# A change to a kernel

A Trainium2 kernel in raw Bass. Each change is traced through the code before it is run; then its result is given, and at the end why.

## The inputs

The reference program's inputs, by name, type and shape:

~~~text
x: float32 [4, 512, 128]
ctx_1024: float32 [4, 77, 128]
mask_1xSxS2_ff0: float32 [1, 512, 77]
L0_attn_wq: float32 [128, 128]
L0_attn_bq: float32 [128]
L0_attn_wk: float32 [128, 128]
L0_attn_bk: float32 [128]
L0_attn_wv: float32 [128, 128]
L0_attn_bv: float32 [128]
L0_attn_wo: float32 [128, 128]
L0_attn_bo: float32 [128]
L0_xattn_Wq: float32 [128, 128]
L0_xattn_bq: float32 [128]
L0_xattn_Wk: float32 [128, 128]
L0_xattn_bk: float32 [128]
L0_xattn_Wv: float32 [128, 128]
L0_xattn_bv: float32 [128]
L0_xattn_Wo: float32 [128, 128]
L0_xattn_bo: float32 [128]
L0_ffn_gate_w: float32 [128, 8]
L0_ffn_gate_b: float32 [8]
L0_ffn_w1: float32 [8, 128, 1024]
L0_ffn_b1: float32 [8, 1024]
L0_ffn_w2: float32 [8, 512, 128]
L0_ffn_b2: float32 [8, 128]
L1_attn_wq: float32 [128, 128]
L1_attn_bq: float32 [128]
L1_attn_wk: float32 [128, 128]
L1_attn_bk: float32 [128]
L1_attn_wv: float32 [128, 128]
L1_attn_bv: float32 [128]
L1_attn_wo: float32 [128, 128]
L1_attn_bo: float32 [128]
L1_xattn_kernel_q: float32 [128, 128]
L1_xattn_bias_q: float32 [128]
L1_xattn_kernel_k: float32 [128, 128]
L1_xattn_bias_k: float32 [128]
L1_xattn_kernel_v: float32 [128, 128]
L1_xattn_bias_v: float32 [128]
L1_ffn_w1: float32 [512, 128]
L1_ffn_conv_w: float32 [512, 1, 3]
L1_ffn_conv_b: float32 [512]
L1_ffn_w2: float32 [128, 512]
~~~

## The kernel

This version passes the check below. Parts that the changes do not touch are left out, as marked.

~~~python
from contextlib import ExitStack
import math
import numpy as np
import concourse.bass as bass
from concourse import mybir
from concourse.alu_op_type import AluOpType as ALU
ACT = mybir.ActivationFunctionType
AX = mybir.AxisListType
F32 = mybir.dt.float32
BF16 = mybir.dt.bfloat16
I32 = mybir.dt.int32
U32 = mybir.dt.uint32
P = 128
NB, S, D = 4, 512, 128
QT = S // P
NT = NB * QT
NH, HD = 16, 8
SC = 77
HG = 4
UNITS = NH // HG
UN = UNITS * NB
TERMS = 6
RUNS = 3
GR = 8
HR = HD * GR
SHIFT = 2
NE, FF = 8, 512
FC = FF // P
W_PIECES = NE + NE // 2
MT = 2 * NT + NE
CODED = 4
ROUND = 1.5 * 2 ** 23
VW = 32
EPS = 1e-5
FREE = 1
MASKED = -1e30
Q_RUNS = ((0, 3, 0, True), (3, 2, 1, True), (5, 1, 2, True))
K_RUNS = ((0, 3, 0, False), (3, 2, 0, False), (5, 1, 0, False))
def wait(e, sem, value):
    if isinstance(value, int) and value <= 0:
        return
    e.wait_ge(sem, value)
SLOT_DMAS = 2
TURNS = 3
class Attention:
    def __init__(self, name, ln, order, keys, causal):
        self.name, self.ln, self.order, self.keys, self.causal = name, ln, order, keys, causal
        self.kt = -(-keys // P)
        self.kp = min(keys, P)
        self.first = UN * order
        def item(q, n_q, h, n_h, n):
            return range(q, q + n_q), range(h, h + 2 * n_h - 1, 2), n
        if keys < P:
            self.items = [item(q, 2, j, 2, keys) for j in (1, 0) for q in range(0, QT, 2)]
        elif causal:
            self.items = [item(0, 1, 1, 2, P), item(1, 1, 1, 2, 2 * P), item(0, 1, 0, 2, P),
                          item(2, 1, 1, 1, 3 * P), item(2, 1, 0, 1, 3 * P), item(1, 1, 0, 2, 2 * P),
                          item(2, 1, 3, 1, 3 * P), item(3, 1, 1, 1, 4 * P), item(2, 1, 2, 1, 3 * P),
                          item(3, 1, 3, 1, 4 * P), item(3, 1, 0, 1, 4 * P), item(3, 1, 2, 1, 4 * P)]
        else:
            self.items = [item(q, 1, h, 1, keys) for q in range(QT) for h in (1, 3, 0, 2)]
    def first_query(self, kt):
        return kt * P if self.causal else 0
A0, X0, A1 = Attention("A0", 0, 0, S, True), Attention("X0", 1, 1, SC, False), Attention("A1", 3, 2, S, False)
ATTS = (A0, X0, A1)
class Layer:
    def __init__(self, ln):
        self.ln = ln
X1, F1 = Layer(4), Layer(5)
LAST_NORMS = ((X1, 0), (F1, 0), (X1, 1), (F1, 1), (X1, 2), (X1, 3), (F1, 2), (F1, 3))
def norm_number(ln, b):
    return 4 * ln + b if ln < X1.ln else 4 * X1.ln + [(a.ln, k) for a, k in LAST_NORMS].index((ln, b))
def norm_ahead(ln, b, apart):
    n = norm_number(ln, b)
    same = [k for k in range(n) if (k in LAST_F1) == (ln == F1.ln)]
    same = [k for k in same if ln == F1.ln or apart == 1 or k % 2 == n % 2]
    return same[-1] if same else None
LAST_F1 = [norm_number(F1.ln, b) for b in range(NB)]
STREAMS = (range(0, 2 * UN), range(2 * UN, 3 * UN))
def layer(g):
    return ATTS[g // UN]
def batch(g):
    return g % UN // UNITS
def last_of_stream(g):
    return (2 if g < 2 * UN else 3) * UN - 1
def chunk_at(g):
# ... lines 87 to 100 stand in the diff
    if g == X0.first:
        return None
    return u if u >= 0 and last_of_stream(u) == last_of_stream(g) else None
def beside_units():
    w = {(2, "a"): ("k", X0, 0), (3, "a"): ("v", X0, 0)}
    for b in range(NB - 1):
        w |= {(4 * b + 4, "c"): ("merge", A0, b), (4 * b + 5, "a"): ("proj", A0, b),
              (4 * b + 7, "b"): ("turn", X0, b), (4 * b + 7, "c"): ("q", X0, b)}
    w |= {(18, "a"): ("merge", A0, 3), (19, "a"): ("proj", A0, 3), (21, "a"): ("turn", X0, 3), (22, "a"): ("q", X0, 3)}
    for b, g in enumerate((23, 26, 30)):
        w |= {(g, "a"): ("merge", X0, b), (g + 1, "a"): ("proj", X0, b)}
    w |= {(32, "a"): ("q", A1, 2), (32, "c"): ("k", A1, 2), (33, "a"): ("v", A1, 2), (35, "b"): ("turn", A1, 3),
          (35, "c"): ("q", A1, 3), (36, "a"): ("k", A1, 3), (37, "c"): ("v", A1, 3)}
    for b in range(NB - 1):
        w |= {(36 + 4 * b, "c"): ("merge", A1, b), (37 + 4 * b, "a"): ("proj", A1, b)}
    w |= {(34, "a"): ("cross_k", X1, 0), (34, "c"): ("cross_v", X1, 0)}
    for b in range(NB - 1):
        w |= {(38 + 4 * b, "c"): ("turn", X1, b), (39 + 4 * b, "a"): ("cross_q", X1, b),
              (39 + 4 * b, "b"): ("cross_score", X1, b)}
    for b in range(NB - 2):
        w |= {(40 + 4 * b, "a"): ("cross_turn", X1, b), (40 + 4 * b, "b"): ("cross_out", X1, b),
              (43 + 4 * b, "c"): ("turn", F1, b)}
    return w
BESIDE = beside_units()
EXP_IN = {(39 + 4 * b, "c"): b for b in range(NB - 1)}
MOMENTS_IN = {5: (X0, 0), 9: (X0, 1), 13: (X0, 2), 19: (X0, 3), 33: (A1, 3), 37: (X1, 0), 40: (F1, 0), 41: (X1, 1),
              44: (F1, 1), 45: (X1, 2)}
NORM_IN = {6: (X0, 0), 10: (X0, 1), 14: (X0, 2), 20: (X0, 3), 34: (A1, 3), 38: (X1, 0), 41: (F1, 0), 42: (X1, 1),
           45: (F1, 1), 46: (X1, 2)}
INTEGERS_IN = {42: 0, 46: 1}
SPLIT_IN = {3: (X0, 0, 1), 8: (X0, 0, 0), 12: (X0, 1, 0), 16: (X0, 2, 0), 23: (X0, 3, 0),
            33: (A1, 2, 0), 34: (A1, 2, 1), 36: (A1, 3, 0), 37: (A1, 3, 1)}
def split_number(a, b, z):
    if a is X0:
        return 2 * NB + (0 if z else 1 + b)
    return (0 if a is A0 else 3 * NB + 1) + 2 * b + z
def qf_read_by(a, b, z):
    if a is X0 or b == 0:
        return split_number(a, b, 0 if a is A1 else z)
    return split_number(a, b - 1, z) + 1
def stacked_by(a, b, z):
    if z == 0:
        return 16 * RUNS * (NB * a.order + b + 1)
    return 16 * RUNS * (b + 1 if a is A0 else NB + 1 if a is X0 else NB + 2 + b)
def build(nc, d, out):
    es = ExitStack()
    with es:
        def sb(name, shape, dt=F32):
            return es.enter_context(nc.sbuf_tensor(name, shape, dt))
        def ps(name, shape, dt=F32):
            return es.enter_context(nc.psum_tensor(name, shape, dt))
        def sem(name):
            return es.enter_context(nc.semaphore(name))
        s = {n: sem(f"att_{n}") for n in """up_in up_dve up_act part1 rest part2 part3 roped
            stacked_q stacked_k values neg_hi neg scores probs masked pv pv_out reciprocal biased""".split()}
        s["filled"] = [sem(f"filled{i}") for i in range(TURNS)]
        s["emptied"] = [sem(f"emptied{i}") for i in range(TURNS)]
        s["slot"] = [sem(f"slot{i}") for i in range(UNITS)]
        s["shifted"] = [sem(f"shifted{i}") for i in range(UNITS)]
        chunk0 = [chunk_at(g) for g in range(3 * UN + 1)]
        xs = sb("x_sb", [P, NT, D])
        stats = sb("stats", [P, QT, 6])
        mv = sb("mv", [P, QT, 2])
        var = sb("var", [P, QT])
        rstd = sb("rstd", [P, QT])
        mhalf = sb("mhalf", [P, QT])
        xn = sb("xn", [P, QT, D])
        xnT = sb("xnT", [P, 2, S])
        ident = sb("ident", [P, P])
        identb = sb("identb", [P, P], BF16)
        ones_row = sb("ones_row", [1, P])
        pair_q, even_q = sb("pair_q", [P, 2 * P], BF16), sb("even_q", [P, 2 * P], BF16)
        behind_pair, behind_even = sb("behind_pair", [P, 2 * P], BF16), sb("behind_even", [P, 2 * P], BF16)
        parts = sb("parts", [P, 2, 3, S], BF16)
        rest = sb("rest", [P, 2, S])
        vraw = sb("vraw", [P, NT, D])
        vx = sb("vx", [P, NB, D])
        stk = sb("stk", [P, UNITS, 2, 2, S], BF16)
        fill = sb("fill", [P, 2, S], BF16)
        vsl = sb("vsl", [P, UNITS, QT, HG, VW])
# ... lines 181 to 206 left out
        before = sb("before", [P, P], BF16)
# ... lines 208 to 406 left out
        def max_pe(e, g, m):
            a, slot = layer(g), g % UNITS
            tiles, hs, keys = a.items[m]
            if m == 0:
                e.wait_ge(s["slot"][slot], 16 * SLOT_DMAS * (g // UNITS + 1))
            bank = take_bank(e, (g, m))
            at = 0
            for qt in tiles:
                for h in hs:
                    j, pp = heads(h)
                    r = rows_of(j)
                    o = bank[:, at:at + keys]
                    at += keys
                    mm = e.matmul(o, stk[r, slot, 0, pp, qt * P:(qt + 1) * P], stk[r, slot, 1, pp, 0:keys],
                                  start=True, stop=not a.causal)
                    if a.causal:
                        o = o[:, qt * P:(qt + 1) * P]
                        e.matmul(o, half(pair_q, j), half(behind_pair, j), start=False, stop=False)
                        mm = e.matmul(o, half(even_q, j), half(behind_even, j), start=False, stop=True)
            mm.then_inc(is_filled((g, m)), 1)
        def max_dve(e, g, m):
            a = layer(g)
            tiles, hs, keys = a.items[m]
            k = len(tiles) * len(hs)
            if m == 0:
                wait(e, s["neg"], g - 1)
            e.wait_ge(*filled((g, m)))
            o = mx[:, g % 2, hs.start % 2, hs.start // 2:hs.start // 2 + len(hs), tiles.start:tiles.stop]
            e.tensor_reduce(o.rearrange("p h q -> p q h"),
                            bank_of((g, m))[:, 0:k * keys].rearrange("p (q h k) -> p q h k", q=len(tiles), h=len(hs)),
                            AX.X, ALU.max, negate=True).then_inc(is_emptied((g, m)), 1)
        def neg_pool(e, g):
            for m in range(len(layer(g).items) - TURNS, len(layer(g).items)):
                e.wait_ge(*emptied((g, m)))
            if g > 1:
                e.wait_ge(*filled(("turn", g - 2)))
            src = mx[:, g % 2].rearrange("p j h q -> p j (h q)")
            of = neg[:, g % 2].rearrange("p j c h q -> p j c (h q)")
            e.tensor_copy(of[:, :, 0], src).then_inc(s["neg_hi"], 1)
            e.wait_ge(s["neg_hi"], g + 1)
            e.tensor_tensor(of[:, :, 1], src, of[:, :, 0], ALU.subtract).then_inc(s["neg"], 1)
        def turn_pe(e, g):
            e.wait_ge(s["neg"], g + 1)
            bank = take_bank(e, ("turn", g))
            e.transpose(bank[:].bitcast(BF16)[0:8 * QT, 0:P], neg[:, g % 2].rearrange("p j c h q -> p (j c h q)"),
                        identb[:]).then_inc(is_filled(("turn", g)), 1)
        def turn_dve(e, g):
            e.wait_ge(*filled(("turn", g)))
            if g > 1:
                e.wait_ge(s["shifted"][(g - 2) % UNITS], 16 * ((g - 2) // UNITS + 1))
            e.tensor_copy(negT[:, g % 2, :], bank_of(("turn", g))[:].bitcast(BF16)[0:8 * QT, 0:P])\
                .then_inc(is_emptied(("turn", g)), 1)
# ... lines 459 to 462 left out
        def load_sp(e, g):
            a, slot, b = layer(g), g % UNITS, batch(g)
# ... lines 465 to 479 left out
        def values_pool(e, g):
            a, slot, b = layer(g), g % UNITS, batch(g)
# ... lines 482 to 500 left out
        def scores_pe(e, g, kt, i):
            a, slot, j, pp = layer(g), g % UNITS, i // 2, i % 2
            if kt == 0 and i == 0:
                e.wait_ge(s["shifted"][slot], 16 * (g // UNITS + 1))
            q0 = a.first_query(kt)
            if pp == 0:
                wait(e, s["probs"], 2 * (chunk0[g] + kt - 1) + j + 1)
            r = rows_of(j)
            mm = e.matmul(bank_st[j][0:a.kp, pp, 0:S - q0], stk[r, slot, 1, pp, kt * P:kt * P + a.kp],
# ... lines 510 to 512 left out
        def probs_of(g, kt):
            return (kt if layer(g).kt > 1 else g) % 2
        def exp_act(e, g, kt, j):
            a = layer(g)
            n = S - a.first_query(kt)
            e.wait_ge(s["scores"], 2 * (chunk0[g] + kt) + j + 1)
            if j == 0:
                wait(e, s["pv"], chunk0[g] + kt - 1)
            e.activation(probs[0:a.kp, probs_of(g, kt), j:HG:2, 0:n], bank_st[j][0:a.kp, :, 0:n], ACT.Exp,
                         scale=1 / math.sqrt(HD)).then_inc(s["probs"], 1)
        def mask_pool(e, g, kt, j):
            n = 2 * (chunk0[g] + kt) + j
            e.wait_ge(s["probs"], n + 1)
            o = probs[:, probs_of(g, kt), j:HG:2, 0:P]
            e.affine_select(out=o, in_=o, compare_op=ALU.is_ge, fill=0.0, base=0, pattern=[[0, 2], [1, P]],
                            channel_multiplier=-1).then_inc(s["masked"], 1)
        def pv_pe(e, g, kt):
            a, slot = layer(g), g % UNITS
            n = chunk0[g] + kt
            q0 = a.first_query(kt)
            if kt == 0:
# ... lines 534 to 536 left out
            for h in range(HG):
                mm = e.matmul(bank_pv[VW * h:VW * (h + 1), q0:S], vsl[0:a.kp, slot, kt, h, :],
                              probs[0:a.kp, probs_of(g, kt), h, 0:S - q0], start=(kt == 0), stop=(kt == a.kt - 1),
                              skip_group_check=True)
            mm.then_inc(s["pv"], 1)
        def last_pv_pe(e, g):
            pv_pe(e, g, layer(g).kt - 1)
# ... lines 544 to 691 left out
                e.dma_start(to[:, first:first + rows, :], src).then_inc(s["stacked_k" if z else "stacked_q"], 16)
        def beside_pe(e, g, place, part):
            task, a, b = BESIDE.get((g, place), (None, None, None))
            if task == "turn" and part == 0:
                norm_pe(e, a.ln, b)
            elif task == "q":
                stage_q_pe(e, a, b, 0, part)
            elif task == "k":
                stage_q_pe(e, a, b, 1, part)
            elif task == "v":
                stage_v_pe(e, a, b, part)
            elif task == "merge" and part == 0:
                merge_pe(e, a, b)
            elif task == "proj":
                proj_pe(e, a, b, part)
            elif task == "cross_k" and part == 0:
                cross_k_pe(e)
            elif task == "cross_v" and part == 0:
                cross_v_pe(e)
            elif task == "cross_q" and part == 0:
                cross_q_pe(e, b)
            elif task == "cross_score" and part == 0:
                cross_score_pe(e, b)
            elif task == "cross_turn" and part == 0:
                cross_turn_pe(e, b)
            elif task == "cross_out" and part == 0:
                cross_out_pe(e, b)
        def beside_act(e, g, place):
            task, a, b = BESIDE.get((g, place), (None, None, None))
            if task == "turn":
                norm_act(e, a.ln, b)
            elif task == "q":
                stage_q_act(e, a, b, 0)
            elif task == "k":
                stage_q_act(e, a, b, 1)
            elif task == "v":
                stage_v_act(e, a, b)
            elif task == "merge":
                merge_act(e, a, b)
            elif task == "cross_k":
                cross_k_act(e)
            elif task == "cross_q":
                cross_q_act(e, b)
            elif task == "cross_turn":
                cross_turn_act(e, b)
            elif task == "cross_out":
                cross_out_act(e, b)
            if (g, place) in EXP_IN:
                cross_exp_act(e, EXP_IN[(g, place)])
        def beside_dve(e, g, place):
            task, a, b = BESIDE.get((g, place), (None, None, None))
            if task == "proj":
                proj_dve(e, a, b)
            elif task == "cross_v":
                cross_v_dve(e)
            elif task == "cross_score":
                cross_score_dve(e, b)
            elif task == "cross_turn":
                cross_sum_dve(e, b)
        def beside_pool(e, g, step):
            if g in NORM_IN:
                a, b = NORM_IN[g]
                if step == 0:
                    norm_pool(e, a.ln, b)
                elif step == 1:
                    normalise(e, a.ln, b)
                elif step == 2 and a in ATTS:
                    bias_pool(e, a, b)
            if g in INTEGERS_IN and step == 2:
                integers_of(e, INTEGERS_IN[g])
            if BESIDE.get((g, "b"), (None,))[0] == "cross_out" and step == 3:
                cross_add_pool(e, BESIDE[(g, "b")][2])
            if g in SPLIT_IN:
                split_pool(e, *SPLIT_IN[g], step)
            if g == 1 and step == 3:
                parts_pool(e)
        def unit_pe(e, g):
            a, u = layer(g), finished_in(g)
            first = g == STREAMS[0].start or g == STREAMS[1].start
            for c in range(a.kt):
# ... lines 772 to 785 stand in the diff
                            finish_pe(e, u)
                        if c == 3:
                            beside_pe(e, g, "c", 0)
                    if i == 3:
                        if c:
                            pv_pe(e, g, c - 1)
# ... lines 792 to 797 stand in the diff
                            beside_pe(e, g, "b", 0)
                        if c == 3:
                            beside_pe(e, g, "c", 1)
            if a is X0:
                if g == X0.first:
                    turn_pe(e, g + 1)
                last_pv_pe(e, g - 1)
                if u is not None:
                    finish_pe(e, u)
                beside_pe(e, g, "a", 0)
                beside_pe(e, g, "a", 1)
                if g + 2 <= last_of_stream(g):
                    turn_pe(e, g + 2)
        def unit_dve(e, g):
            a, u = layer(g), finished_in(g)
            for c in range(a.kt):
# ... lines 814 to 822 stand in the diff
                            finish_dve(e, u)
                if a is not X0 and c != 2:
                    beside_dve(e, g, "abbc"[c])
                if c == 2 and g in INTEGERS_IN:
                    scales_dve(e, INTEGERS_IN[g])
            if a is X0:
                if g == X0.first:
                    turn_dve(e, g + 1)
                if u is not None:
                    finish_dve(e, u)
                beside_dve(e, g, "a")
                if g + 2 <= last_of_stream(g):
                    turn_dve(e, g + 2)
            if g in MOMENTS_IN:
                after, b = MOMENTS_IN[g]
                if after is A1:
                    combine_dve(e, 2, b)
                moments_dve(e, after.ln, b)
        def turned_in(g):
            return [g + 1] if g < last_of_stream(g) else []
        def unit_act(e, g):
            a = layer(g)
            first = g == STREAMS[0].start or g == STREAMS[1].start
            for c in range(a.kt):
                exp_act(e, g, c, 0)
                exp_act(e, g, c, 1)
                if c == 0:
                    if not first:
                        pv_out_act(e, g - 1)
                    beside_act(e, g, "a")
                if c == 1:
                    beside_act(e, g, "b")
                if c == 3:
                    beside_act(e, g, "c")
        def unit_pool(e, g):
            a = layer(g)
            for c in range(a.kt):
                if a.causal:
                    mask_pool(e, g, c, 0)
# ... lines 862 to 868 stand in the diff
            if a.kt == 1:
                for step in range(4):
                    beside_pool(e, g, step)
        def unit_sp(e, g):
            if UNITS <= g % (2 * UN) + 3 and g + 3 <= last_of_stream(g):
                load_sp(e, g + 3)
            if layer(g) is not X0 or g == X0.first:
                for t in turned_in(g):
                    shift_sp(e, t)
            if layer(g) is X0 and g + 2 <= last_of_stream(g):
                shift_sp(e, g + 2)
            if g - 1 in SPLIT_IN:
                stack_dma(e, *SPLIT_IN[g - 1])
            if g == 0:
                parts_in_dma(e)
            if g == 1:
                fill_dma(e, X0)
            if 2 <= g < 2 + len(fills_of(A1)):
                dst, src = fills_of(A1)[g - 2]
                e.dma_start(dst, src).then_inc(s_filled, 16)
            for dst, src in later[2 * g:2 * g + 2]:
                e.dma_start(dst, src).then_inc(s_later, 16)
            if g < W_PIECES:
                weights_sp(e, g)
            if g == W_PIECES:
                parts_out_sp(e)
            if g == W_PIECES + 1:
                e.wait_ge(m["zeroed"], 1)
                e.dma_start(scr_xn.rearrange("(t p) d -> p t d", p=P), zero[:].unsqueeze(1).to_broadcast([P, MT, D]))\
                    .then_inc(s_zero, 16)
        def end_pe(e, g):
            last_pv_pe(e, g)
            if layer(g) is X0:
                finish_pe(e, g - 1)
            finish_pe(e, g)
            merge_pe(e, layer(g), NB - 1)
            for part in range(2):
                proj_pe(e, layer(g), NB - 1, part)
            for i in range(TURNS):
                e.wait_ge(s["emptied"][i], jobs[i])
        def end_act(e, g):
            pv_out_act(e, g)
            merge_act(e, layer(g), NB - 1)
        def end_dve(e, g):
            if layer(g) is X0:
                finish_dve(e, g - 1)
            finish_dve(e, g)
            proj_dve(e, layer(g), NB - 1)
        up_banks = [bank_st[0][:, 0], bank_st[0][:, 1], bank_st[1][:, 0], bank_st[1][:, 1]]
        def roped(z):
            return probs[:, 1, z]
        def stage0_pe(e, b):
            x, w = turned_x(e, 0, b), wts["A0"]
            for i, t in enumerate((w["wq"], wsw[0], w["wk"], wsw[1])):
                wait(e, s["up_dve"], 4 * (b - 1) + i + 1)
                e.matmul(up_banks[i], t[:], x, start=True, stop=True).then_inc(s["up_in"], 1)
            wait(e, s["up_act"], b)
            for j in range(QT):
                i = e.matmul(bank_pv[:, j * D:(j + 1) * D], x[:, j * P:(j + 1) * P], w["wv"][:], start=True, stop=True)
            i.then_inc(s["up_in"], 1)
            xnT_free[b] = (s["up_in"], 5 * (b + 1))
        def stage0_dve(e, b):
            for z in range(2):
                e.wait_ge(s["up_in"], 5 * b + 2 * z + 1)
                wait(e, s["roped"], 2 * (b - 1) + z + 1)
                e.scalar_tensor_tensor(probs[:, 0, z], up_banks[2 * z], wts["A0"]["bk" if z else "bq"][:], cos_sin[:, 0],
                                       ALU.add, ALU.mult).then_inc(s["up_dve"], 1)
                e.wait_ge(s["up_in"], 5 * b + 2 * z + 2)
                e.scalar_tensor_tensor(probs[:, 0, 2 + z], up_banks[2 * z + 1], bsw[z][:], cos_sin[:, 1],
                                       ALU.add, ALU.mult).then_inc(s["up_dve"], 1)
        def rest0_dve(e, b):
            for z in range(2):
                n = 2 * b + z
                e.wait_ge(s["part1"], n + 1)
                wait(e, s["part3"], n - 1)
                e.tensor_tensor(rest[:, z], roped(z), parts[:, z, 0], ALU.subtract).then_inc(s["rest"], 1)
        def roped_pool(e, b):
            for z in range(2):
                e.wait_ge(s["up_dve"], 4 * b + 2 * z + 2)
                wait(e, s["rest"], 2 * (b - 1) + z + 1)
# ... lines 949 to 999 left out
        def all_maxima_pe(e, g):
            for k in range(len(layer(g).items)):
                max_pe(e, g, k)
        def all_maxima_dve(e, g):
            for k in range(len(layer(g).items)):
                max_dve(e, g, k)
        def first_stream_pe(e):
# ... lines 1007 to 1014 left out
            all_maxima_pe(e, 0)
            stage0_pe(e, 3)
            turn_pe(e, 0)
            all_maxima_pe(e, 1)
            e.wait_ge(s["rest"], 2 * NB)
            e.wait_ge(s["up_act"], NB)
            e.wait_ge(s_out_w, 16 * len(out_loads))
            e.wait_ge(s_soon, 16 * len(soon))
            for g in STREAMS[0]:
                unit_pe(e, g)
            end_pe(e, STREAMS[0][-1])
        def first_stream_dve(e):
            moments_dve(e, 0, 0)
            normed_dve(e, 0, 0)
            moments_dve(e, 0, 1)
            normed_dve(e, 0, 1)
            e.wait_ge(s_w, 16 * len(loads))
            stage0_dve(e, 0)
            moments_dve(e, 0, 2)
            rest0_dve(e, 0)
            normed_dve(e, 0, 2)
            stage0_dve(e, 1)
            moments_dve(e, 0, 3)
            rest0_dve(e, 1)
            normed_dve(e, 0, 3)
            stage0_dve(e, 2)
            rest0_dve(e, 2)
            all_maxima_dve(e, 0)
            stage0_dve(e, 3)
            turn_dve(e, 0)
            rest0_dve(e, 3)
            all_maxima_dve(e, 1)
            for g in STREAMS[0]:
                unit_dve(e, g)
            end_dve(e, STREAMS[0][-1])
        def first_stream_act(e):
            norm_act(e, 0, 0)
            norm_act(e, 0, 1)
            stage0_act(e, 0)
            norm_act(e, 0, 2)
            stage0_act(e, 1)
            norm_act(e, 0, 3)
            stage0_act(e, 2)
            stage0_act(e, 3)
            for g in STREAMS[0]:
                unit_act(e, g)
            end_act(e, STREAMS[0][-1])
        def first_stream_pool(e):
            norm_pool(e, 0, 0)
            norm_pool(e, 0, 1)
            e.memset(vsl[:], 0.0).then_inc(s_padded, 1)
            e.wait_ge(s_padded, 1)
            e.memset(vsl[:, :, :, :, HD:HD + 1], 1.0).then_inc(s_padded, 1)
            e.wait_ge(s_padded, 2)
            for b in range(NB):
                roped_pool(e, b)
                if b + 2 < NB:
                    norm_pool(e, 0, b + 2)
                part3_pool(e, b)
                bias_pool(e, A0, b)
                if b == 0:
                    values_pool(e, 0)
                if b == 2:
                    neg_pool(e, 0)
            neg_pool(e, 1)
            for g in STREAMS[0]:
                unit_pool(e, g)
        def first_stream_sp(e):
            for b in range(NB):
                if b == NB - 1:
                    shift_sp(e, 0)
                for z in range(2):
                    stack_dma(e, A0, b, z)
                if b == 0:
                    e.wait_ge(s_filled0, 16 * len(fills_of(A0)))
                    for g in range(UNITS):
                        load_sp(e, g)
            for g in STREAMS[0]:
                unit_sp(e, g)
        def second_stream_pe(e):
            norm_pe(e, A1.ln, 0)
            stage1_pe(e, 0)
            norm_pe(e, A1.ln, 1)
            stage1_pe(e, 1)
# ... lines 1099 to 1105 stand in the diff
            last_layers_pe(e)
        def second_stream_dve(e):
            combine_dve(e, 2, 0)
            moments_dve(e, A1.ln, 0)
            normalise(e, A1.ln, 0)
            split1_dve(e, 0)
            combine_dve(e, 2, 1)
            moments_dve(e, A1.ln, 1)
            normalise(e, A1.ln, 1)
            combine_dve(e, 2, 2)
            moments_dve(e, A1.ln, 2)
            all_maxima_dve(e, 32)
# ... lines 1118 to 1124 stand in the diff
        def second_stream_act(e):
            norm_act(e, A1.ln, 0)
            stage1_act(e, 0)
            stack_dma(e, A1, 0, 1)
            norm_act(e, A1.ln, 1)
            stage1_act(e, 1)
            norm_act(e, A1.ln, 2)
            for g in STREAMS[1]:
                unit_act(e, g)
            last_layers_act(e)
        def second_stream_pool(e):
            fetch_pool(e, range(0, 6))
            norm_pool(e, A1.ln, 0)
            fetch_pool(e, range(6, 11))
            norm_pool(e, A1.ln, 1)
            fetch_pool(e, range(11, 14))
            norm_pool(e, A1.ln, 2)
            fetch_pool(e, range(14, NT))
            values_pool(e, 32)
# ... lines 1144 to 1150 stand in the diff
            i.then_inc(f["ends"], 1)
            for g in STREAMS[1]:
                unit_pool(e, g)
            last_layers_pool(e)
        def second_stream_sp(e):
            stack_dma(e, A1, 0, 0)
            for g in range(32, 36):
                load_sp(e, g)
            shift_sp(e, 32)
            for z in range(2):
                stack_dma(e, A1, 1, z)
            for g in STREAMS[1]:
                unit_sp(e, g)
        m = {n: sem(f"M0_{n}") for n in """gate_proj logits top top_at top_f picked routed kept sum_in
            rank count floor cum base place tile_le tile_f tile_e
            diff expo plus recip gates zeroed scattered xT xT_out hidden silu act actT actT_out y_in y_out
            weighed""".split()}
        m |= {n: [sem(f"M0_{n}{i}") for i in range(2)] for n in ("tile_in", "stored")}
        m["got"] = [sem(f"M0_got{i}") for i in range(NB)]
        def moe_dve(e, ln):
            def work(b):
                e.wait_ge(m["gate_proj"], b + 1)
                e.tensor_copy(lg[:], bank_max[0][:, 0:QT * NE].rearrange("p (q n) -> p q n", q=QT))\
                    .then_inc(m["logits"], 1)
                e.wait_ge(m["logits"], FREE + b + 1)
                take_wait(e)
                for j in range(QT):
                    e.max(top[:, j, :], lg[:, j, :]).then_inc(m["top"], 1)
                e.wait_ge(m["top"], QT * (b + 1))
                take_wait(e)
                for j in range(QT):
                    e.max_index(top_at[:, j, :], top[:, j, :], lg[:, j, :]).then_inc(m["top_at"], 1)
                e.tensor_copy(top_v[:, bass.ds(4 * b, QT), :], top[:, :, 0:2])
                e.wait_ge(m["top_at"], QT * (b + 1))
                e.tensor_copy(top_f[:], top_at[:, :, 0:2]).then_inc(m["top_f"], 1)
                e.wait_ge(m["top_f"], b + 1)
                for k in range(2):
                    e.tensor_tensor(picked[:, k, bass.ds(4 * b, QT), :],
                                    iota_e[:].unsqueeze(1).to_broadcast([P, QT, NE]),
                                    top_f[:, :, k].unsqueeze(2).to_broadcast([P, QT, NE]),
                                    ALU.is_equal).then_inc(m["picked"], 1)
                e.wait_ge(m["picked"], 2 * (b + 1))
                e.tensor_tensor(routed[:, bass.ds(4 * b, QT), :], picked[:, 0, bass.ds(4 * b, QT), :],
                                picked[:, 1, bass.ds(4 * b, QT), :], ALU.add).then_inc(m["routed"], 1)
            paced_dve(e, ln, lambda b: None, work, kept=True)
            e.wait_ge(m["routed"], NB)
            with nc.allow_low_precision("sums of up to 16 ones"):
                e.tensor_reduce(routed_sum[:], routed[:].rearrange("p t n -> p n t"), AX.X, ALU.add)\
                    .then_inc(m["sum_in"], 1)
            e.tensor_tensor(gate_t[:, 0], top_v[:, :, 1], top_v[:, :, 0], ALU.subtract).then_inc(m["diff"], 1)
            e.wait_ge(m["count"], 1)
            e.tensor_scalar(small["count"][:], bank_max[1][:, 0:NE], P - 1.0, 1.0 / P, ALU.add, ALU.mult)\
                .then_inc(m["floor"], 1)
            e.wait_ge(m["floor"], 1)
            e.tensor_scalar(small["tiles"][:], small["count"][:], -0.5 + 0.5 / P, ROUND, ALU.add, ALU.add)\
                .then_inc(m["floor"], 1)
            e.wait_ge(m["floor"], 2)
            e.tensor_scalar(small["count"][:], small["tiles"][:], -ROUND, None, ALU.add).then_inc(m["floor"], 1)
            e.wait_ge(m["floor"], 3)
            e.tensor_tensor_scan(small["cum"][:], onesf[:, 0:NE], small["count"][:], 0.0, ALU.mult, ALU.add)\
                .then_inc(m["cum"], 1)
            e.wait_ge(m["cum"], 1)
            e.tensor_tensor(small["base"][:], small["cum"][:], small["count"][:], ALU.subtract).then_inc(m["base"], 1)
            e.tensor_tensor(tile_le[:], small["cum"][:].unsqueeze(1).to_broadcast([P, MT, NE]),
                            iota_t[:].unsqueeze(2).to_broadcast([P, MT, NE]), ALU.is_le).then_inc(m["tile_le"], 1)
            e.wait_ge(m["rank"], 1)
            e.wait_ge(m["base"], 1)
            e.scalar_tensor_tensor(place[:], small["base"][:].unsqueeze(1).to_broadcast([P, NT, NE]),
                                   float(P), bank_max[0][:, 0:NT * NE].rearrange("p (t n) -> p t n", n=NE),
                                   ALU.mult, ALU.add).then_inc(m["place"], 1)
            e.wait_ge(m["place"], 1)
            for k in range(2):
                e.tensor_tensor(place_of[:, k], picked[:, k], place[:], ALU.mult).then_inc(m["place"], 1)
            e.wait_ge(m["place"], 3)
            e.tensor_reduce(place_f[:], place_of[:], AX.X, ALU.add).then_inc(m["place"], 1)
            e.wait_ge(m["place"], 4)
            e.tensor_copy(place_u[:], place_f[:]).then_inc(m["place"], 1)
            e.wait_ge(m["tile_le"], 1)
            e.tensor_reduce(tile_f[:], tile_le[:], AX.X, ALU.add).then_inc(m["tile_f"], 1)
            e.wait_ge(m["tile_f"], 1)
# ... lines 1231 to 1709 left out
        for _, _, n in part_srcs:
            at.append(at[-1] + n // P)
# ... lines 1712 to 1752 left out
        def fills_of(a):
            l = [(scr[a.name][z, :, :, :, t].rearrange("b h d n -> (h d) b n"),
                  fill[:, z].unsqueeze(1).to_broadcast([P, NB, S])) for t in range(TERMS, GR) for z in range(1 if a is X0 else 2)]
            if a is X0:
                l.append((scr_kx[:, :, TERMS:GR].rearrange("h d t b n -> (h d) t (b n)"),
# ... lines 1758 to 1843 left out
def lay_out(i):
# ... lines 1845 to 1871 left out
    return {k: np.ascontiguousarray(v) for k, v in o.items()}
def kernel(**inputs):
# ... lines 1874 to 1876 left out
    arrays = {f"in_{k}": v for k, v in lay_out(inputs).items()}
    d = {k[3:]: nc.dram_tensor(k, v.shape, mybir.dt.from_np(v.dtype), kind="ExternalInput").ap() for k, v in arrays.items()}
# ... lines 1879 to 1882 left out
~~~

## The check

Each version is built for the chip and then run in the instruction-level simulator with its race detector on. The run must end, and the outputs must be finite and agree with the reference within bounds. A version can fail by a data race, a semaphore race, a deadlock, NaN or inf, wrong values, a read of memory that it has not written, or a refusal by the build. The simulator fills memory that was never written with NaN and refuses most reads of bytes that still belong to an earlier tile.

## Change 1, to the kernel above

~~~diff
--- before.py
+++ after.py
@@ -87,14 +87,22 @@
     return sum(layer(u).kt for u in range(g))
 def maxima_beside(g, c):
     beside = [[], [], [], []]
-    if g + 2 > last_of_stream(g):
+    a, kt = layer(g), layer(g).kt
+    u = g + 2
+    if a is A1 and c < kt // 2:
+        u = g + 1
+    if u > last_of_stream(g):
         return beside
-    items, kt = layer(g + 2).items, layer(g).kt
-    left = list(range(len(items) * c // kt, len(items) * (c + 1) // kt))
+    n = len(layer(u).items)
+    left = list(range(n * c // kt, n * (c + 1) // kt))
+    if a is A1:
+        c, n = c % (kt // 2), n // 2
+        left = [k + (n if u == g + 1 else 0) for k in range(n * c // (kt // 2), n * (c + 1) // (kt // 2))]
+    items = layer(u).items
     for i in range(4):
         if left and items[left[0]][1].start % 2 != i // 2:
-            beside[i].append(left.pop(0))
-    beside[3] += left
+            beside[i].append((u, left.pop(0)))
+    beside[3] += [(u, k) for k in left]
     return beside
 def finished_in(g):
     u = g - (2 if layer(g) is X0 else 1)
@@ -772,14 +780,14 @@
                 beside = maxima_beside(g, c)
                 for i in range(4):
                     for k in beside[i]:
-                        max_pe(e, g + 2, k)
+                        max_pe(e, *k)
                     scores_pe(e, g, c, i)
                     if a is X0:
                         continue
                     if i == 0:
                         if c == 0:
                             beside_pe(e, g, "a", 0)
-                        if c == 1:
+                        if c == 1 and a is not A1:
                             for t in turned_in(g):
                                 turn_pe(e, t)
                         if c == 2 and u is not None:
@@ -792,6 +800,9 @@
                         elif not first:
                             last_pv_pe(e, g - 1)
                     if i == 3:
+                        if c == 2 and a is A1:
+                            for t in turned_in(g):
+                                turn_pe(e, t)
                         if c == 0:
                             beside_pe(e, g, "a", 1)
                         if c == 1:
@@ -814,9 +825,12 @@
                 beside = maxima_beside(g, c)
                 for i in range(4):
                     for k in beside[i]:
-                        max_dve(e, g + 2, k)
+                        max_dve(e, *k)
+                    if a is A1 and c == 2 and i == 3:
+                        for t in turned_in(g):
+                            turn_dve(e, t)
                     if a is not X0 and i == 0:
-                        if c == 1:
+                        if c == 1 and a is not A1:
                             for t in turned_in(g):
                                 turn_dve(e, t)
                         if c == 2 and u is not None:
@@ -862,7 +876,9 @@
                     mask_pool(e, g, c, 1)
                 if a.kt > 1:
                     beside_pool(e, g, c)
-            if g + 2 <= last_of_stream(g):
+            if a is A1 and g < last_of_stream(g):
+                neg_pool(e, g + 1)
+            elif a is not A1 and g + 2 <= last_of_stream(g):
                 neg_pool(e, g + 2)
             if g < last_of_stream(g):
                 values_pool(e, g + 1)
@@ -1099,7 +1115,8 @@
             all_maxima_pe(e, 32)
             turn_pe(e, 32)
             norm_pe(e, A1.ln, 2)
-            all_maxima_pe(e, 33)
+            for k in range(len(A1.items) // 2):
+                max_pe(e, 33, k)
             e.wait_ge(s["up_act"], NB + 6)
             for g in STREAMS[1]:
                 unit_pe(e, g)
@@ -1118,7 +1135,8 @@
             turn_dve(e, 32)
             split1_dve(e, 1)
             normalise(e, A1.ln, 2)
-            all_maxima_dve(e, 33)
+            for k in range(len(A1.items) // 2):
+                max_dve(e, 33, k)
             for g in STREAMS[1]:
                 unit_dve(e, g)
             last_layers_dve(e)
@@ -1144,7 +1162,6 @@
             neg_pool(e, 32)
             bias_pool(e, A1, 0)
             bias_pool(e, A1, 1)
-            neg_pool(e, 33)
             bias_pool(e, A1, 2)
             for end in (0, S + 1):
                 i = e.memset(f_xT[:, :, end:end + 1], 0.0)
~~~

### Trace

1. Hunks in order.
 - `maxima_beside`: for A1, chunks c=0,1 serve unit g+1 and chunks c=2,3 serve g+2. Entries become `(u, k)`. It touches the rotating maxima banks, `mx` and the `filled`/`emptied` semaphores.
 - `unit_pe`: calls `max_pe(e, *k)`. For A1, `turn_pe(g+1)` moves from c=1, i=0 to c=2, i=3.
 - `unit_dve`: calls `max_dve(e, *k)`. For A1, `turn_dve(g+1)` moves to c=2, i=3, inside the i loop.
 - `unit_pool`: A1 now issues `neg_pool(g+1)` at the end of unit g, instead of `neg_pool(g+2)`.
 - Second stream PE and DVE preambles: only items 0..7 of unit 33.
 - Second stream Pool preamble: `neg_pool(e, 33)` removed.

2. Item coverage. `A1.items` has 16 entries and kt is 4. With `n // 2` = 8, c=0 gives range(0,4)+8 = 8..11 of g+1, and c=1 gives 12..15 of g+1. c=2 reduces to 0 and gives 0..3 of g+2; c=3 gives 4..7 of g+2. Unit 33 has 0..7 from the preamble and 8..15 from unit 32. Unit 34 has 0..7 from unit 32 and 8..15 from unit 33. Unit 46 has `u` = 47 for c=0,1 and 48 for c=2,3, and 48 > 47 returns four empty lists. Unit 47 gets nothing. Each item is made once. For A0 and X0, `u = g + 2` and the first `left` equals the old expression, so those units are unchanged.

3. Order inside a chunk. A1 heads run 1,3,0,2. `start % 2 != i // 2` is true for parity 1 at i=0,1 and for parity 0 at i=2,3, so one item goes beside each i. `(u, left.pop(0))` unpacks into `max_pe(e, g, m)` properly. PE and DVE both use this function and keep the same item order.

4. Is `mx` overwritten early? Unit g+2 uses `mx[:, g % 2]`, and item 0 waits `wait(e, s["neg"], (g+2)-1)`, that is neg ≥ g+1. `neg_pool(g)` provides that at the end of Pool unit g-1. For unit 34 in unit 32, the wait is neg ≥ 33, from `neg_pool(32)` in the preamble. The half-filled g+1 data lies in the other parity. Closed by that wait.

5. Is `neg` overwritten early? `neg_pool(g+1)` writes parity (g+1)%2 and waits `filled(("turn", g - 1))`. That transpose was issued in PE unit g-2 (for g=32 and 33, in the first stream and in the preamble). The count of neg stays sequential: 33 after `neg_pool(32)`, 34 after `neg_pool(33)`, and so on. Closed.

6. Are the operands in the slot when the items read them? Item 0 of g+2 waits `s["slot"][slot]`, and items 8..15 follow it on the PE queue. `load_sp(g+2)` is issued in SP unit g-1. The waits in `load_sp` are left out. The shift of g+1 still follows its turn, which follows neg, which follows the last maxima, so it does not overwrite rows still being read for maxima.

7. Can the moved turn proceed? In unit g PE reaches c=2, i=3 and runs `turn_pe(g+1)`, whose first line is `e.wait_ge(s["neg"], g + 2)`. Only `neg_pool(g+1)` meets it, and Pool issues that after `beside_pool(e, g, c)` for c=0..3 of the same unit g. Its own inputs, items 13..15 of g+1, came from chunk 1, so they are ready. The new condition is that no Pool side step of unit g may need PE, ACT, DVE or SP work that comes after the turn in unit g. Before the change the turn needed a neg from Pool unit g-1, so this condition did not exist. The question has to be put to each side task.

8. Splits: 33 `(A1, 2, 0)` uses q from (32,"a"); 34 `(A1, 2, 1)` uses k from (32,"c"); 36 `(A1, 3, 0)` uses q from (35,"c"); 37 `(A1, 3, 1)` uses k from (36,"a"). All are from earlier units. SP issues `stack_dma(A1, 3, 0)` in unit 37 after `shift_sp(38)`, while Pool unit 37 splits z=1. The z=1 parts were stacked last in SP unit 35, so the printed `parts[:, z]` layout gives no cycle. The body of `split_pool` is left out.

9. Norms: 34, 38, 41, 42, 45 and 46 use moments issued at the end of DVE units 33, 37, 40, 41, 44 and 45. Each is in the preceding unit, hence before the blocked point. `cross_add_pool` runs at step 3 of units 40 and 44, after `cross_out` at place "b", which PE and ACT do at c=1, before the turn. These close.

10. Integers: `INTEGERS_IN = {42: 0, 46: 1}`. In Pool unit 42 step 2 runs `integers_of(e, INTEGERS_IN[g])`, before `neg_pool(43)`. In DVE unit 42 the partner is `if c == 2 and g in INTEGERS_IN: scales_dve(...)`, placed after the whole i loop of c=2. The new lines put `turn_dve(43)` at i=3 of that loop, so it now stands ahead of `scales_dve(0)` on the DVE queue. The Trainium skill's tensor engine page describes VectorE's queue as strict FIFO, and a blocked wait holds everything behind it.

11. Values in unit 42. DVE waits `filled(("turn", 43))`. PE can fill it only after neg ≥ 44. Pool reaches `neg_pool(43)`, which brings neg to 44, only after `integers_of(0)`. If the integers need the scales, they wait for `scales_dve(0)`, which is behind DVE's wait. The cycle is DVE turn → PE turn → Pool neg → Pool integers → DVE scales → DVE turn. No other printed instruction can break it.

12. Does `integers_of` wait for the scales? Both bodies are left out. The names, `ROUND`, the shared index from `INTEGERS_IN`, and the pairing of DVE chunk 2 with Pool step 2 fit a scale taken per row, then a rounding of the scaled values. The normalised F1 batch 0 exists from `NORM_IN[41]`, so the scale can be computed first. The reverse dependence (scales reading integers) would leave the rounding with nothing to scale by. The dependence is very likely, though not printed. In the old code `turn_dve(43)` ran at c=1 with neg 44 already given by Pool unit 41, so the pair met freely.

13. Remaining places. `end_pe` waits on `jobs[i]`, which are counted as banks are taken, so the moved jobs do not break the totals. In unit 47 `turned_in` is empty and no neg is issued. Unit 32 runs the turn of 33 in c=2 after `neg_pool(33)`; no integer step is in that unit. Units 32 to 41 therefore flow, and the first stop is unit 42.

14. Weighing. Data hazards on `mx`, `neg` and the slots close by their waits. The fault found is an ordering cycle, certain on every schedule given that the integers wait for the scales, and first met in unit 42. The one unseen link is the wait inside `integers_of`. The forecast is a hang of DVE, PE and Pool in the second stream.

Verdict before the run: it deadlocks (chance of passing: 14 in 100).

### Result

The version deadlocked.

~~~text
DeadlockException: Deadlock detected!
simulate(): machine quiescent with 13 timeline(s) still parked — deadlock:
  Core 0: PE waits for PL, PL waits for DVE, DVE waits for PE.
  Core 0: PE is stuck at I-7216 (EventSemaphore, just before kernel.py:459): att_neg (Sem112) is 43 and must be >= 44. PL I-9878 (TensorTensor, kernel.py:455) would add 1, but comes 11 instructions after I-9863, where PL is stuck; 4 more instructions would add to it.
  Core 0: PL is stuck at I-9863 (TensorScalarPtr, kernel.py:1562): F1_scale (Sem220) is 0 and must be >= 1. DVE I-12208 (Reciprocal, kernel.py:1558) would add 1, but comes 4 instructions after I-12201, where DVE is stuck; 3 more instructions would add to it.
  Core 0: DVE is stuc
~~~

## Trying a fix

Steps 10 and 11 found this: PE wants `att_neg` 44 in the turn of unit 43, Pool wants `F1_scale` 1 inside `integers_of`, and DVE's Reciprocal stands 4 instructions behind its stop. The message confirms step 12's unseen wait; its DVE line is cut. The scales must precede the turn.

~~~diff
--- before.py
+++ after.py
@@ -827,7 +827,4 @@
                     for k in beside[i]:
                         max_dve(e, *k)
-                    if a is A1 and c == 2 and i == 3:
-                        for t in turned_in(g):
-                            turn_dve(e, t)
                     if a is not X0 and i == 0:
                         if c == 1 and a is not A1:
@@ -840,4 +837,7 @@
                 if c == 2 and g in INTEGERS_IN:
                     scales_dve(e, INTEGERS_IN[g])
+                if a is A1 and c == 2:
+                    for t in turned_in(g):
+                        turn_dve(e, t)
             if a is X0:
                 if g == X0.first:
~~~

`scales_dve` now stands ahead of `turn_dve` in units 42 and 46, so Pool can finish the integers and reach `neg_pool`. Nothing else changes places: the turn was already the last DVE work of chunk 2, and its order against bank jobs is kept. `scales_dve` likely needs only rows normalised in units 41 and 45. The risks are unseen waits in the scale, integer and split bodies, and a race that the hang hid. Chance of passing: 85 in 100.

The patched version passed the check.

The pass confirms that putting `scales_dve` ahead of `turn_dve` cures the cycle, and it showed no second fault; the patched version was not run on a chip. The forecast's "the turn was already the last DVE work of chunk 2" is false for units 42 and 46, where `scales_dve` followed it. There the turn gives up its place ahead of the scales. By the printed code, issuing `neg_pool(e, g + 1)` after Pool's step 1 would also break the cycle, since Pool would then give the neg before the integers. So the forecast's "The scales must precede the turn" is too strict.

## Why change 1 failed

The deciding rule is that a wait cannot be met by work queued behind that same wait, whether directly or through a ring of waits on other engines. It follows from the code and the message. Before the change, the neg for the turn came from the preceding Pool unit and the turn stood in chunk 1, ahead of the scales. The Trainium skill's tensor engine page gives VectorE and GpSimd strict FIFO queues, so a chip would hang too (not run).

The trace in hindsight. Steps 7, 10 and 11 decided it.

Step 6 is false in "`load_sp(g+2)` is issued in SP unit g-1": for g = 32 and 33 the loads of 34 and 35 come from `for g in range(32, 36)` in the preamble of `second_stream_sp`.

Step 12 was a guess about a left-out body, and the message settles it. The count of neg there also settles that Pool got through `neg_pool(42)`. Steps 6 and 8 rested on the left-out `load_sp` and `split_pool`. Step 13 rested its totals on `end_pe`, whose only printed call closes the first stream; the moved jobs are in the second, which ends in the left-out `last_layers_pe`. The trace named no second fault, and the patched version's run showed none.

To carry over. When a producer call moves to the end of an engine's unit and its consumer moves within the same unit, list every side step now standing before each on every queue, and check that none waits for work queued behind the consumer, including steps that occur in only a few units.
